# A change to a kernel

A Trainium2 kernel in raw Bass. Each change is traced through the code before it is run; then its result is given, and at the end why.

## The inputs

From the reference program:

~~~python
kernel_name = 'mk_decoder_preln_d1_seqx_r8_ec0aa5'
~~~

The reference program's inputs, by name, type and shape:

~~~text
x: float32 [2, 256, 256]
ctx_2048: float32 [2, 512, 256]
mask_BxS2_bk0: bool [2, 512]
L0_attn_Wq: float32 [256, 256]
L0_attn_bq: float32 [256]
L0_attn_Wk: float32 [256, 256]
L0_attn_bk: float32 [256]
L0_attn_Wv: float32 [256, 256]
L0_attn_bv: float32 [256]
L0_attn_Wo: float32 [256, 256]
L0_attn_bo: float32 [256]
L0_ffn_router_weight: float32 [16, 256]
L0_ffn_router_bias: float32 [16]
L0_ffn_gate_up_proj: float32 [16, 256, 512]
L0_ffn_gate_up_proj_bias: float32 [16, 512]
L0_ffn_down_proj: float32 [16, 256, 256]
L0_ffn_down_proj_bias: float32 [16, 256]
~~~

## The kernel

This version passes the check below. Parts that the changes do not touch are left out, as marked.

~~~python
from contextlib import ExitStack
import concourse.bass as bass
from concourse import mybir
F32 = mybir.dt.float32
F32R = mybir.dt.float32r
BF16 = mybir.dt.bfloat16
U8 = mybir.dt.uint8
ALU = mybir.AluOpType
ACT = mybir.ActivationFunctionType
AX = mybir.AxisListType
P = 128
B, S, D = 2, 256, 256
M = 512
H, DH = 16, 16
E, F = 16, 256
TOP_K = 4
T = B * S
NC = T // P
QC = S // P
KD = D // P
KM = M // P
HG = 4
NG = H // HG
G8 = P // DH
HP = 32
EPS = 1e-5
ALPHA, LIMIT = 1.702, 7.0
NEG = -1e30
GU = 2 * F * KD
DW = D * KD
def decoder_layer(nc, x_d, ctx_d, ctxT_d, wqkv_d, wo_d, params_d, rows_d, mask_d, dbias_d, we_d, out_d):
    ctx = ExitStack()
    with ctx:
        def sb(name, shape, dt=F32):
            return ctx.enter_context(nc.sbuf_tensor(name, shape, dt))
        def sem(name):
            return ctx.enter_context(nc.semaphore(name))
        PS = ctx.enter_context(nc.psum_tensor("PS", [P, 8, 512], F32))
# ... lines 39 to 42 left out
        wo = sb("wo", [P, KD, D])
# ... lines 44 to 51 left out
        routerT = params[:, 4 + 4 * E:].rearrange("p (k e) -> p k e", k=KD)
# ... lines 53 to 62 left out
        xb = sb("xb", [P, NC, D])
        xn = sb("xn", [P, NC, D])
        xT = sb("xT", [P, KD, T])
# ... lines 66 to 76 left out
        att = sb("att", [P, NC, D])
        attT = sb("attT", [P, KD, T])
        x2 = sb("x2", [P, NC, D])
        x3 = sb("x3", [P, NC, D])
        stats = sb("stats", [P, NC, 6])
        mv = sb("mv", [P, NC, 2])
# ... lines 83 to 110 left out
        XH = sb("XH", [P, KD, T], F32R)
        XL = sb("XL", [P, KD, T], F32R)
# ... lines 113 to 116 left out
        HH = [sb(f"HH{i}", [P, KD, T], F32R) for i in range(2)]
        HL = [sb(f"HL{i}", [P, KD, T], F32R) for i in range(2)]
# ... lines 119 to 121 left out
        gcl, sig, glu, upc, hid = (kblk[:, i // 2, 4 * (i % 2):4 * (i % 2) + 4, :].rearrange("p (m h) s -> p m (h s)", m=2)
                                   for i in range(5))
        acc = x3
        qkv_in = [sem(f"w{n}_in") for n in "qkv"]
        x_in, param_in, row_in, ctx_in, ctxT_in, wo_in, mask_in, dbias_in = (
# ... lines 127 to 130 left out
        dve_step = sem("dve_step")
        bn_done, stat_done, rstd_done, xn_done = sem("bn_done"), sem("stat_done"), sem("rstd_done"), sem("xn_done")
        lnT_done = sem("lnT_done")
        xT_done = [sem(f"xT_done{b}") for b in range(B)]
        attT_done = [sem(f"attT_done{b}") for b in range(B)]
        q_ps, k_ps, v_ps = sem("q_ps"), sem("k_ps"), sem("v_ps")
# ... lines 137 to 139 left out
        pt0_done, pt1_done, av_done, o_done = sem("pt0_done"), sem("pt1_done"), sem("av_done"), sem("o_done")
        back_done, att_done, proj_done = (sem(n) for n in ("back_done", "att_done", "proj_done"))
        pen_done, valid_ps, valid_done = sem("pen_done"), sem("valid_ps"), sem("valid_done")
        xs_done, xbias_done, xexp_done, xpT_done = sem("xs_done"), sem("xbias_done"), sem("xexp_done"), sem("xpT_done")
        xpt_done, xav_done, x3_done = sem("xpt_done"), sem("xav_done"), sem("x3_done")
        xh_done, xl_done = sem("xh_done"), sem("xl_done")
        logit_ps, dlog_done, elog_done, score_done = sem("logit_ps"), sem("dlog_done"), sem("elog_done"), sem("score_done")
        scoreT_ps, scoreT_done, dbias_ps = sem("scoreT_ps"), sem("scoreT_done"), sem("dbias_ps")
        whg_done, wlg_done, whd_done, wld_done = sem("whg_done"), sem("wlg_done"), sem("whd_done"), sem("wld_done")
        gu_done, gcl_done, upc_done, sig_done, glu_done = (
            sem(n) for n in ("gu_done", "gcl_done", "upc_done", "sig_done", "glu_done"))
        hid_done, hh_done, hl_done, y_done, acc_done = (
            sem(n) for n in ("hid_done", "hh_done", "hl_done", "y_done", "acc_done"))
        out_done = sem("out_done")
        XS_BANK, XT_BANK, XV_BANK = (7, 0, 4, 5), (1, 2, 6, 7), (3, 0, 4, 5)
        NV = 2 * B * NG
        TAIL = 2 * NG + 3
        block = ctx.enter_context(nc.Block())
        def wait(eng, s, value):
            if not isinstance(value, int) or value > 0:
                eng.wait_ge(s, value)
        def all_experts(eng, body):
            for e in (0, 1):
                body(e, e, 0)
            with eng.Fori(1, E // 2 - 1) as pair:
                for slot in (0, 1):
                    body(pair * 2 + slot, slot, pair)
            for e in (E - 2, E - 1):
                body(e, e % 2, e // 2)
# ... lines 169 to 171 left out
        def _(sp):
# ... lines 173 to 175 left out
            for e in range(2):
                sp.dma_start(raw_g[e][:, :], we_d[e, :, 0:GU]).then_inc(raw_g_in[e], 16)
                sp.dma_start(raw_w[e][:, :], we_d[e, :, GU:]).then_inc(raw_w_in[e], 16)
            sp.dma_start(wo[:, :, :], wo_d).then_inc(wo_in, 16)
            sp.dma_start(ctxT[:, :, :], ctxT_d).then_inc(ctxT_in, 16)
            sp.dma_start(ctx_sb[:, :, :], ctx_d.rearrange("b (c p) d -> p (b c) d", p=P)).then_inc(ctx_in, 16)
# ... lines 182 to 193 left out
        def _(pool):
            step = [0]
            def link(ins):
                step[0] += 1
                ins.then_inc(const_step, 1)
                pool.wait_ge(const_step, step[0])
            g = nc.gpsimd
            g.memset(warm[:, :], 0.0).then_inc(warm_done, 1)
            g.memset(half[:, :], -0.5)
            link(g.memset(ident[:, :], 0.0))
            g.affine_select(out=ident[:, :], in_=ident[:, :], compare_op=ALU.not_equal, fill=1.0, base=0,
                            pattern=[[-1, P]], channel_multiplier=1).then_inc(ident_done, 1)
            link(g.memset(causal[:, :], 0.0))
            link(g.affine_select(out=causal[:, :], in_=causal[:, :], compare_op=ALU.is_ge, fill=NEG, base=0,
                                 pattern=[[-1, P]], channel_multiplier=1))
            pool.wait_ge(ident_done, 1)
            g.tensor_copy(ident_bf[:, :], ident[:, :])
            link(g.memset(headmask[:, :], 1.0))
            link(g.affine_select(out=headmask[:, :], in_=headmask[:, :], compare_op=ALU.is_ge, fill=0.0, base=0,
                                 pattern=[[-DH, G8]], channel_multiplier=1))
            link(g.affine_select(out=headmask[:, :], in_=headmask[:, :], compare_op=ALU.is_ge, fill=0.0, base=DH - 1,
                                 pattern=[[DH, G8]], channel_multiplier=-1))
            g.memset(ones_bf[:, :], 1.0)
# ... lines 217 to 219 left out
            def rstds(n):
                rows_ = slice(0, NC) if n == 0 else slice((n - 1) % B * QC, (n - 1) % B * QC + QC)
                pool.wait_ge(stat_done, n + 1)
                g.tensor_tensor(rstd[:, rows_], ve[:, rows_], half[:, rows_], ALU.pow).then_inc(rstd_done, 1)
# ... lines 224 to 226 left out
            for c in range(NC):
                i = g.tensor_tensor(xb[:, c, :], x[:, c, :], bo_b, ALU.add)
            i.then_inc(const_done, 1)
            for k in range(KD):
# ... lines 231 to 234 left out
            def low_gate_up(e, slot):
                wait(pool, whg_done, e + 1)
                wait(pool, gu_done, (e - 1) * 4)
                g.tensor_tensor(WLg[slot][:, :, :, :].rearrange("p k g f -> p (k g f)"), raw_g[slot][:, :],
                                WHg[slot][:, :, :, :].rearrange("p k g f -> p (k g f)").bitcast(F32), ALU.subtract
                                ).then_inc(wlg_done, 1)
            def low_down(e, slot):
                wait(pool, whd_done, e + 1)
                wait(pool, y_done, (e - 1) * 2)
                g.tensor_tensor(WLd[slot][:, :, :].rearrange("p k d -> p (k d)"), raw_w[slot][:, :],
                                WHd[slot][:, :, :].rearrange("p k d -> p (k d)").bitcast(F32), ALU.subtract
                                ).then_inc(wld_done, 1)
# ... lines 247 to 251 left out
            def expert(e, slot, pair):
                for m in range(2):
                    pool.wait_ge(sig_done, e * 2 + (m + 1))
                    wait(pool, hid_done, e * 2 + (m - 1))
                    g.tensor_tensor(glu[:, m, :], gcl[:, m, :], sig[:, m, :], ALU.mult).then_inc(glu_done, 1)
                if not isinstance(e, int) or e + 2 < E:
                    low_gate_up(e + 2, slot)
                if not isinstance(e, int) or e + 1 < E:
                    low_down(e + 1, 1 - slot)
            all_experts(pool, expert)
        @block.scalar
        def _(act):
            a = nc.scalar
            act.dma_start(rows[:, :], rows_d.rearrange("(a n) -> a n", a=1).to_broadcast([P, 2 * D + E])).then_inc(row_in, 16)
            act.dma_start(params[:, :], params_d).then_inc(param_in, 16)
            act.dma_start(mask8[:, :], mask_d.rearrange("(a n) -> a n", a=1)).then_inc(mask_in, 16)
            act.dma_start(dbias[:, :], dbias_d).then_inc(dbias_in, 16)
            a.preload_act_table_set("natural_log_exp_and_others")
            act.wait_ge(lnT_done, 2)
            a.activation(xT[:, :, S:T], PS[:, 1, :].rearrange("p (k n) -> p k n", k=KD), ACT.Copy).then_inc(xT_done[1], 1)
            def high_gate_up(e, slot, pair):
                act.wait_ge(raw_g_in[slot], pair * 16 + 16)
                wait(act, gu_done, (e - 1) * 4)
                a.activation(WHg[slot][:, :, :, :].rearrange("p k g f -> p (k g f)"), raw_g[slot][:, :], ACT.Copy
                             ).then_inc(whg_done, 1)
            def high_down(e, slot, pair):
                act.wait_ge(raw_w_in[slot], pair * 16 + 16)
                wait(act, y_done, (e - 1) * 2)
                a.activation(WHd[slot][:, :, :].rearrange("p k d -> p (k d)"), raw_w[slot][:, :], ACT.Copy
                             ).then_inc(whd_done, 1)
            high_gate_up(0, 0, 0)
            high_down(0, 0, 0)
            high_gate_up(1, 1, 0)
            def exps(v):
                u, qc = divmod(v, 2)
                if v >= 2:
                    act.wait_ge(pT_done, v - 1)
                for h in range(HG):
                    if h % 2 == 0:
                        act.wait_ge(max_done, 3 * u + 1 + qc * (1 + h // 2))
                    if qc == 0:
                        i = a.activation(pr0[:, h, :], PS[:, 0, h * P:(h + 1) * P], ACT.Exp, bias=nmax[:, 0, h:h + 1])
# ... lines 294 to 297 left out
            def context_exp(c):
                act.wait_ge(xbias_done, c + 1)
                if c >= 2:
                    act.wait_ge(xpT_done, c - 1)
                a.activation(xp[c % 2], PS[:, XS_BANK[c], :], ACT.Exp, bias=xbias[:, c:c + 1], scale=D ** -0.5,
                             accum_out=xsum[:, c:c + 1]).then_inc(xexp_done, 1)
            def context_take(c):
                act.wait_ge(xpT_done, c + 1)
                if c >= 2:
                    act.wait_ge(xav_done, c - 1)
                a.activation(xpt[c % 2].rearrange("p h q -> p (h q)"), PS[:, XT_BANK[c], :], ACT.Copy
                             ).then_inc(xpt_done, 1)
            for v in range(NV + 2):
# ... lines 311 to 317 left out
                if 1 <= v <= NV and (v - 1) % 2 == 1:
                    w = v - 1
                    act.wait_ge(pT_done, w + 1)
                    if w >= 2:
                        act.wait_ge(av_done, w - 1)
                    a.activation(pt1[:, :, :, :].rearrange("p c h q -> p (c h q)"),
                                 PS[:, 4:6, :].rearrange("p b n -> p (b n)"), ACT.Copy).then_inc(pt1_done, 1)
                if v >= 2 and (v - 2) % 2 == 1:
                    u = (v - 2) // 2
                    b, hg = divmod(u, NG)
                    act.wait_ge(av_done, 2 * u + 2)
                    a.activation(osum[:, hg, b * S:(b + 1) * S], PS[:, 6, 0:S], ACT.Copy).then_inc(o_done, 1)
            context_take(1)
            def take_turned(dst, b, bank, n, done):
                act.wait_ge(lnT_done, n)
                a.activation(dst[:, :, b * S:(b + 1) * S], PS[:, bank, :].rearrange("p (k n) -> p k n", k=KD), ACT.Copy
                             ).then_inc(done, 1)
            def high_x(b):
                act.wait_ge(xT_done[b], 3)
                a.activation(XH[:, :, b * S:(b + 1) * S], xT[:, :, b * S:(b + 1) * S], ACT.Copy).then_inc(xh_done, 1)
            take_turned(attT, 1, 7, 5, attT_done[1])
            take_turned(xT, 1, 7, 6, xT_done[1])
            context_exp(2)
            take_turned(xT, 0, 1, 7, xT_done[0])
            context_exp(3)
            context_take(2)
            high_x(0)
            context_take(3)
            take_turned(xT, 1, 6, 8, xT_done[1])
            high_x(1)
            act.wait_ge(dlog_done, 1)
            a.activation(elog[:, :, :], dlog[:, :, :], ACT.Exp).then_inc(elog_done, 1)
            def expert(e, slot, pair):
                for m in range(2):
                    act.wait_ge(gcl_done, e * 2 + (m + 1))
                    wait(act, glu_done, e * 2 + (m - 1))
                    a.activation(sig[:, m, :], gcl[:, m, :], ACT.Sigmoid, scale=ALPHA).then_inc(sig_done, 1)
                def high(m):
                    act.wait_ge(hid_done, e * 2 + (m + 1))
                    wait(act, y_done, (e - 1) * 2)
                    a.activation(HH[slot][:, m, :], hid[:, m, :], ACT.Copy).then_inc(hh_done, 1)
                high(0)
                if not isinstance(e, int) or e + 2 < E:
                    high_gate_up(e + 2, slot, pair + 1)
                high(1)
                if not isinstance(e, int) or e + 1 < E:
                    high_down(e + 1, 1 - slot, pair + slot)
            all_experts(act, expert)
        @block.vector
        def _(dve):
            v_ = nc.vector
            step = [0]
            def link(ins):
                step[0] += 1
                ins.then_inc(dve_step, 1)
                dve.wait_ge(dve_step, step[0])
            def row_stats(src, c):
                v_.bn_stats(stats[:, c, :], src[:, c, :]).then_inc(bn_done, 1)
            def variances(n, chunks):
                dve.wait_ge(bn_done, NC if n == 0 else NC + n * QC)
                for c in chunks:
                    i = v_.bn_aggr(mv[:, c, :], stats[:, c, :])
                link(i)
                cs = slice(chunks[0], chunks[-1] + 1)
                v_.tensor_scalar(ve[:, cs], mv[:, cs, 1], EPS, None, ALU.add).then_inc(stat_done, 1)
            def normalise(src, n, chunks):
                dve.wait_ge(rstd_done, n + 1)
                for c in chunks:
                    v_.tensor_scalar(xn[:, c, :], src[:, c, :], mv[:, c, 0:1], rstd[:, c:c + 1], ALU.subtract, ALU.mult
                                     ).then_inc(xn_done, 1)
            dve.wait_ge(x_in, 16)
            for c in range(NC):
                row_stats(x, c)
            variances(0, range(NC))
            normalise(x, 0, range(NC))
            dve.wait_ge(lnT_done, 1)
            v_.tensor_copy(xT[:, :, 0:S], PS[:, 0, :].rearrange("p (k n) -> p k n", k=KD)).then_inc(xT_done[0], 1)
            dve.wait_ge(param_in, 16)
            v_.tensor_scalar(bup1[:, :, :], gub[:, :, 1, :], 1.0, None, ALU.add)
            dve.wait_ge(mask_in, 16)
            link(v_.tensor_copy(maskf[:, :], mask8[:, :]))
            v_.tensor_scalar(pen[:, :], maskf[:, :], -1.0, -NEG, ALU.add, ALU.mult).then_inc(pen_done, 1)
            v_.tensor_reduce(valid1[:, :], maskf[:, :].rearrange("p (b m) -> p b m", b=B), AX.X, ALU.max).then_inc(pen_done, 1)
            def take_keys(m):
                dve.wait_ge(k_ps, m + 1)
                v_.tensor_scalar(kT[:, m, :], PS[:, 4 + m, :], bk[:, m:m + 1], DH ** -0.25, ALU.add, ALU.mult
                                 ).then_inc(k_done, 1)
            def take_queries(m):
                dve.wait_ge(q_ps, m + 1)
                v_.tensor_scalar(qT[:, m, :], PS[:, 2 + m, :], bq[:, m:m + 1], DH ** -0.25, ALU.add, ALU.mult
                                 ).then_inc(q_done, 1)
            def separate_keys(k):
                dve.wait_ge(k_done, k + 1)
                for h in range(G8):
                    i = v_.tensor_scalar(kblk[:, k, h, :], kT[:, k, 0:S], headmask[:, h:h + 1], None, ALU.mult)
                i.then_inc(kblk_dve, 1)
# ... lines 414 to 420 left out
            def take_values(b):
                for c in range(b * QC, (b + 1) * QC):
                    dve.wait_ge(v_ps, c // 2 * 2 + 2)
                    v_.tensor_tensor(vp[:, c, :, 0:DH], PS[:, 6 + c // 2, (c % 2) * D:(c % 2 + 1) * D].rearrange("p (h d) -> p h d", d=DH),
                                     bv_b.rearrange("p (h d) -> p h d", d=DH), ALU.add).then_inc(v_done, 1)
            take_values(0)
            separate_keys(1)
            def outputs(b):
                dve.wait_ge(back_done, b + 1)
                heads = PS[:, 4:6, :].rearrange("p c (h i) -> p c h i", i=HP)
                link(v_.reciprocal(rsum[:, :, :], heads[:, :, :, DH]))
                for qc in range(QC):
                    v_.tensor_tensor(att[:, b * QC + qc, :].rearrange("p (h i) -> p h i", i=DH), heads[:, qc, :, 0:DH],
                                     rsum[:, qc, :].unsqueeze(2).to_broadcast([P, H, DH]), ALU.mult).then_inc(att_done, 1)
            def residual(b, bank):
                dve.wait_ge(proj_done, b + 1)
                for j in range(QC):
                    i = v_.tensor_tensor(x2[:, b * QC + j, :], PS[:, bank, j * D:(j + 1) * D], xb[:, b * QC + j, :], ALU.add)
                link(i)
                for j in range(QC):
                    row_stats(x2, b * QC + j)
            def context_max(c):
                dve.wait_ge(xs_done, c + 1)
                link(v_.tensor_reduce(xmax[:, c:c + 1], PS[:, XS_BANK[c], :], AX.X, ALU.max))
                v_.tensor_scalar(xbias[:, c:c + 1], xmax[:, c:c + 1], -(D ** -0.5), None, ALU.mult).then_inc(xbias_done, 1)
            def context_weight(c):
                dve.wait_ge(xexp_done, c + 1)
                link(v_.reciprocal(xrec[:, c:c + 1], xsum[:, c:c + 1]))
                link(v_.tensor_tensor(xrv[:, c:c + 1], xrec[:, c:c + 1], valid[:, c // QC:c // QC + 1], ALU.mult))
            def context_out(c):
                dve.wait_ge(xav_done, c + 1)
                v_.scalar_tensor_tensor(out=x3[:, c, :], in0=PS[:, XV_BANK[c], 0:D], scalar=xrv[:, c:c + 1],
                                        in1=x2[:, c, :], op0=ALU.mult, op1=ALU.add).then_inc(x3_done, 1)
            def context_stats(b):
                dve.wait_ge(x3_done, (b + 1) * QC)
                for j in range(QC):
                    row_stats(x3, b * QC + j)
            for v in range(NV + 2):
                if v == TAIL + 3:
                    normalise(x2, 1, (0, 1))
                if v == TAIL + 4:
                    dve.wait_ge(lnT_done, 4)
                    v_.tensor_copy(xT[:, :, 0:S], PS[:, 7, :].rearrange("p (k n) -> p k n", k=KD)).then_inc(xT_done[0], 1)
                if v < NV:
                    u = v // 2
                    if v >= 2:
                        dve.wait_ge(exp_done, v - 1)
                    if v % 2 == 0:
                        dve.wait_ge(sc_done, 3 * u + 1)
                        v_.tensor_reduce(nmax[:, 0, :], PS[:, 0, :].rearrange("p (h k) -> p h k", h=HG), AX.X, ALU.max,
                                         negate=True).then_inc(max_done, 1)
                    else:
                        for j in range(2):
                            dve.wait_ge(sc_done, 3 * u + 2 + j)
                            v_.tensor_reduce(nmax[:, 1, 2 * j:2 * j + 2], PS[:, 1 + j, :].rearrange("p (h k) -> p h k", h=2),
                                             AX.X, ALU.max, negate=True).then_inc(max_done, 1)
                if v == 1:
                    take_values(1)
                if 1 <= v <= NV and (v - 1) % 2 == 0:
                    w = v - 1
                    dve.wait_ge(pT_done, w + 1)
                    if w >= 2:
                        dve.wait_ge(av_done, w - 1)
                    v_.tensor_copy(pt0[:, :, :].rearrange("p h q -> p (h q)"), PS[:, 3, :]).then_inc(pt0_done, 1)
                if v == TAIL:
                    outputs(0)
                    dve.wait_ge(valid_ps, 1)
                    v_.tensor_copy(valid[:, :], PS[:, 7, 0:B]).then_inc(valid_done, 1)
                if v == TAIL + 1:
                    dve.wait_ge(lnT_done, 3)
                    v_.tensor_copy(attT[:, :, 0:S], PS[:, 7, :].rearrange("p (k n) -> p k n", k=KD)).then_inc(attT_done[0], 1)
                if v == TAIL + 2:
                    residual(0, 7)
                    variances(1, (0, 1))
                if v >= NV:
                    context_max(v - NV)
            dve.wait_ge(valid_done, 1)
            context_weight(0)
            context_weight(1)
            outputs(1)
            context_out(0)
            residual(1, 6)
            variances(2, (2, 3))
            normalise(x2, 2, (2, 3))
            context_out(1)
            context_stats(0)
            variances(3, (0, 1))
            normalise(x3, 3, (0, 1))
            context_max(2)
            context_max(3)
            context_weight(2)
            context_weight(3)
            def low_x(b):
                dve.wait_ge(xh_done, b + 1)
                half_ = slice(b * S, (b + 1) * S)
                v_.tensor_tensor(XL[:, :, half_], xT[:, :, half_], XH[:, :, half_].bitcast(F32), ALU.subtract).then_inc(xl_done, 1)
            low_x(0)
            context_out(2)
            context_out(3)
            context_stats(1)
            variances(4, (2, 3))
            normalise(x3, 4, (2, 3))
            low_x(1)
            dve.wait_ge(logit_ps, 1)
            link(v_.tensor_tensor(logits[:, :, :], PS[:, 7, 0:NC * E].rearrange("p (c e) -> p c e", e=E),
                                  rb_b.unsqueeze(1).to_broadcast([P, NC, E]), ALU.add))
            for c in range(NC):
                i = v_.max(top8[:, c, :], logits[:, c, :])
            link(i)
            kth = top8[:, :, TOP_K - 1:TOP_K].to_broadcast([P, NC, E])
            v_.tensor_tensor(dlog[:, :, :], logits[:, :, :], top8[:, :, 0:1].to_broadcast([P, NC, E]), ALU.subtract
                             ).then_inc(dlog_done, 1)
            v_.tensor_tensor(gt[:, :, :], logits[:, :, :], kth, ALU.is_gt)
            link(v_.tensor_tensor(eq[:, :, :], logits[:, :, :], kth, ALU.is_equal))
            link(v_.tensor_reduce(cnt[:, :], gt[:, :, :], AX.X, ALU.add))
            v_.tensor_scalar(need[:, :], cnt[:, :], -1.0, float(TOP_K), ALU.mult, ALU.add)
            for c in range(NC):
                i = v_.tensor_tensor_scan(rank[:, c, :], ones_f[:, :], eq[:, c, :], 0.0, ALU.mult, ALU.add)
            link(i)
            link(v_.tensor_tensor(within[:, :, :], rank[:, :, :], need[:, :].unsqueeze(2).to_broadcast([P, NC, E]), ALU.is_le))
            link(v_.tensor_tensor(sel_eq[:, :, :], eq[:, :, :], within[:, :, :], ALU.mult))
            link(v_.tensor_tensor(sel[:, :, :], sel_eq[:, :, :], gt[:, :, :], ALU.add))
            dve.wait_ge(elog_done, 1)
            link(v_.tensor_tensor(esel[:, :, :], elog[:, :, :], sel[:, :, :], ALU.mult))
            link(v_.tensor_reduce(etot[:, :], esel[:, :, :], AX.X, ALU.add))
            link(v_.reciprocal(erec[:, :], etot[:, :]))
            v_.tensor_tensor(score[:, :, :], esel[:, :, :], erec[:, :].unsqueeze(2).to_broadcast([P, NC, E]), ALU.mult
                             ).then_inc(score_done, 1)
            def weighted_sum(e, slot, chunks):
                for c in chunks:
                    if c % 2 == 0:
                        dve.wait_ge(y_done, e * 2 + (c // 2 + 1))
                    dve.wait_ge(acc_done, e * NC + (c + 1))
                    v_.scalar_tensor_tensor(out=acc[:, c, :], in0=PS[:, 4 + 2 * slot + c // 2, (c % 2) * D:(c % 2 + 1) * D],
                                            scalar=score[:, c, bass.ds(e, 1)], in1=acc[:, c, :], op0=ALU.mult, op1=ALU.add
                                            ).then_inc(acc_done, 1)
            def expert(e, slot, pair):
                def clamp_gate(m):
                    dve.wait_ge(gu_done, e * 4 + (2 * m + 1))
                    wait(dve, glu_done, e * 2 + (m - 1))
                    v_.tensor_scalar(gcl[:, m, :], PS[:, 2 * m, :], gub[:, bass.ds(e, 1), 0, m], LIMIT, ALU.add, ALU.min
                                     ).then_inc(gcl_done, 1)
                def clamp_up(m):
                    dve.wait_ge(gu_done, e * 4 + (2 * m + 2))
                    wait(dve, hid_done, e * 2 + (m - 1))
                    v_.tensor_scalar(upc[:, m, :], PS[:, 2 * m + 1, :], bup1[:, bass.ds(e, 1), m], 1.0 - LIMIT, ALU.add, ALU.max
                                     ).then_inc(upc_done, 1)
                def product(m):
                    dve.wait_ge(glu_done, e * 2 + (m + 1))
                    dve.wait_ge(upc_done, e * 2 + (m + 1))
                    wait(dve, hl_done, e * 2 + (m - 1))
                    v_.scalar_tensor_tensor(out=hid[:, m, :], in0=upc[:, m, :], scalar=1.0 + LIMIT, in1=glu[:, m, :],
                                            op0=ALU.min, op1=ALU.mult).then_inc(hid_done, 1)
                def low(m):
                    dve.wait_ge(hh_done, e * 2 + (m + 1))
                    v_.tensor_tensor(HL[slot][:, m, :], hid[:, m, :], HH[slot][:, m, :].bitcast(F32), ALU.subtract
                                     ).then_inc(hl_done, 1)
                clamp_gate(0)
                clamp_up(0)
                clamp_gate(1)
                if isinstance(e, int) and e == 0:
                    dve.wait_ge(scoreT_ps, 1)
                    v_.tensor_copy(scoreT[:, :], PS[0:E, 5, :]).then_inc(scoreT_done, 1)
                product(0)
                clamp_up(1)
                low(0)
                product(1)
                if isinstance(e, int) and e == 0:
                    low(1)
                    for c in range(NC):
                        dve.wait_ge(dbias_ps, c // 2 * 2 + 2)
                        v_.tensor_tensor(acc[:, c, :], PS[:, 6 + c // 2, (c % 2) * D:(c % 2 + 1) * D], x3[:, c, :], ALU.add
                                         ).then_inc(acc_done, 1)
                elif isinstance(e, int) and e == E - 1:
                    low(1)
                    weighted_sum(e - 1, 1 - slot, range(NC))
                else:
                    weighted_sum(e - 1, 1 - slot, (0, 1))
                    low(1)
                    weighted_sum(e - 1, 1 - slot, (2, 3))
# ... lines 601 to 603 left out
        def _(pe):
            t = nc.tensor
            def transposes(src, b, bank, ready, count):
                for j in range(QC):
                    pe.wait_ge(ready, count - QC + j + 1)
                    for k in range(KD):
                        i = t.transpose(PS[:, bank, (k * 2 + j) * P:(k * 2 + j + 1) * P],
                                        src[:, b * QC + j, k * P:(k + 1) * P], ident[:, :])
                i.then_inc(lnT_done, 1)
            pe.wait_ge(warm_done, 1)
            def keep_warm(bank, n):
                for _ in range(n):
                    t.matmul(PS[:, bank, :], warm[:, 0:P], warm[:, :], start=True, stop=True)
            keep_warm(7, 16)
            pe.wait_ge(ident_done, 1)
            for b in range(B):
                transposes(xn, b, b, xn_done, (b + 1) * QC)
            for b in range(B):
                pe.wait_ge(xT_done[b], 1)
            for j, bank, done in ((1, 4, k_ps), (0, 2, q_ps)):
                pe.wait_ge(qkv_in[j], 16)
                for m in range(KD):
                    for k in range(KD):
                        i = t.matmul(PS[:, bank + m, :], wqkv[:, j, k, m * P:(m + 1) * P], xT[:, k, :], start=(k == 0), stop=(k == KD - 1))
                    i.then_inc(done, 1)
            def project_values(b):
                for c in range(b * QC, (b + 1) * QC):
                    for k in range(KD):
                        i = t.matmul(PS[:, 6 + c // 2, (c % 2) * D:(c % 2 + 1) * D], xT[:, k, c * P:(c + 1) * P], wqkv[:, 2, k, :],
                                     start=(k == 0), stop=(k == KD - 1))
                    i.then_inc(v_ps, 1)
# ... lines 635 to 637 left out
            def scores(v):
                u, qc = divmod(v, 2)
                b, hg = divmod(u, NG)
                g, h0 = hg // 2, (hg % 2) * HG
                if b == 0:
                    pe.wait_ge(kblk_dve, g + 1)
                else:
                    pe.wait_ge(kblk_pool, g + 1)
                if v >= 2:
                    pe.wait_ge(exp_done, v - 1)
                q = qT[:, g, b * S + qc * P:b * S + (qc + 1) * P]
                keys = kblk[:, b * KD + g]
                if qc == 0:
                    out = PS[:, 0, :].rearrange("p (h k) -> p h k", h=HG)
                    t.matmul(out, q, keys[:, h0:h0 + HG, 0:P], start=True, stop=False)
                    t.matmul(out, ident_bf[:, :], causal[:, :].unsqueeze(1).to_broadcast([P, HG, P]), start=False, stop=True
                             ).then_inc(sc_done, 1)
                else:
                    for j in range(2):
                        out = PS[:, 1 + j, :].rearrange("p (h k) -> p h k", h=2)
                        t.matmul(out, q, keys[:, h0 + 2 * j:h0 + 2 * j + 2, :], start=True, stop=False)
                        t.matmul(out[:, :, P:S], ident_bf[:, :], causal[:, :].unsqueeze(1).to_broadcast([P, 2, P]),
                                 start=False, stop=True).then_inc(sc_done, 1)
# ... lines 661 to 689 left out
                        p = pt0[:, h, :] if qc == 0 else pt1[:, kc, h, :]
                        i = t.matmul(PS[HP * h:HP * (h + 1), 6, qc * P:(qc + 1) * P], vp[:, b * QC + kc, hg * HG + h, :], p,
                                     start=(kc == 0), stop=(kc == qc))
                i.then_inc(av_done, 1)
            def turn_back(b):
                u = (b + 1) * NG - 1
                pe.wait_ge(o_done, u + 1)
                pe.wait_ge(pt1_done, min(u + 2, B * NG))
                for qc in range(QC):
                    for hg in range(NG):
                        i = t.transpose(PS[:, 4 + qc, hg * P:(hg + 1) * P], osum[:, hg, b * S + qc * P:b * S + (qc + 1) * P], ident[:, :])
                i.then_inc(back_done, 1)
            def project(b, bank):
                pe.wait_ge(attT_done[b], 1)
                for j in range(QC):
                    c = b * QC + j
                    for k in range(KD):
                        i = t.matmul(PS[:, bank, j * D:(j + 1) * D], attT[:, k, c * P:(c + 1) * P], wo[:, k, :],
                                     start=(k == 0), stop=(k == KD - 1))
                i.then_inc(proj_done, 1)
            def context_scores(c):
                b = c // QC
                pe.wait_ge(xT_done[b], 2)
                for k in range(KD):
                    t.matmul(PS[:, XS_BANK[c], :], xT[:, k, c * P:(c + 1) * P], ctxT[:, b * KD + k, :], start=(k == 0), stop=False)
                t.matmul(PS[:, XS_BANK[c], :], ones_bf[:, :], pen[:, b * M:(b + 1) * M], start=False, stop=True
                         ).then_inc(xs_done, 1)
            def context_turn(c):
                pe.wait_ge(xexp_done, c + 1)
                for j in range(KM):
                    i = t.transpose(PS[:, XT_BANK[c], j * P:(j + 1) * P], xp[c % 2][:, j * P:(j + 1) * P], ident[:, :])
                i.then_inc(xpT_done, 1)
            def context_values(c):
                pe.wait_ge(xpt_done, c + 1)
                for j in range(KM):
                    i = t.matmul(PS[:, XV_BANK[c], 0:D], xpt[c % 2][:, j, :], ctx_sb[:, (c // QC) * KM + j, :],
                                 start=(j == 0), stop=(j == KM - 1))
                i.then_inc(xav_done, 1)
            for v in range(NV + 2):
                if v < NV:
                    scores(v)
                if v == 1:
                    project_values(1)
                if v == NV:
                    context_scores(1)
                if v == NV + 1:
                    context_turn(0)
                if 1 <= v <= NV:
                    turn(v - 1)
                if v >= 2:
                    values(v - 2)
                if v == TAIL:
                    turn_back(0)
                    pe.wait_ge(pen_done, 2)
                    t.matmul(PS[:, 7, 0:B], one1[:, :], valid1[:, :], start=True, stop=True).then_inc(valid_ps, 1)
                if v == TAIL + 1:
                    pe.wait_ge(valid_done, 1)
                    transposes(att, 0, 7, att_done, QC)
                if v == TAIL + 2:
                    pe.wait_ge(wo_in, 16)
                    project(0, 7)
                if v == TAIL + 3:
                    transposes(xn, 0, 7, xn_done, NC + QC)
                if v == TAIL + 4:
                    pe.wait_ge(ctxT_in, 16)
                    context_scores(0)
            context_turn(1)
            turn_back(1)
            pe.wait_ge(ctx_in, 16)
            context_values(0)
            transposes(att, 1, 7, att_done, NC)
            project(1, 6)
            context_values(1)
            transposes(xn, 1, 7, xn_done, NC + 2 * QC)
            context_scores(2)
            context_scores(3)
            transposes(xn, 0, 1, xn_done, NC + 3 * QC)
            context_turn(2)
            context_turn(3)
            context_values(2)
            context_values(3)
            def first_gate_up(b):
                pe.wait_ge(wlg_done, 1)
                pe.wait_ge(xl_done, b + 1)
                for m in range(2):
                    for part in range(2):
                        n = 0
                        for k in range(KD):
                            for w, xx in ((WHg, XH), (WHg, XL), (WLg, XH)):
                                i = t.matmul(PS[:, 2 * m + part, b * S:(b + 1) * S], w[0][:, k, part, m * P:(m + 1) * P],
                                             xx[:, k, b * S:(b + 1) * S], start=(n == 0), stop=(n == 3 * KD - 1))
                                n += 1
                        if b == B - 1:
                            i.then_inc(gu_done, 1)
            first_gate_up(0)
            transposes(xn, 1, 6, xn_done, NC + 4 * QC)
            for b in range(B):
                pe.wait_ge(xT_done[b], 3)
            for c in range(NC):
                for k in range(KD):
                    i = t.matmul(PS[:, 7, c * E:(c + 1) * E], xT[:, k, c * P:(c + 1) * P], routerT[:, k, :], start=(k == 0), stop=(k == KD - 1))
            i.then_inc(logit_ps, 1)
            first_gate_up(1)
            def gate_up(e, slot):
                pe.wait_ge(wlg_done, e + 1)
                for m in range(2):
                    for part in range(2):
                        wait(pe, gcl_done if part == 0 else upc_done, e * 2 + (m - 1))
                        n = 0
                        for k in range(KD):
                            for w, xx in ((WHg, XH), (WHg, XL), (WLg, XH)):
                                i = t.matmul(PS[:, 2 * m + part, :], w[slot][:, k, part, m * P:(m + 1) * P], xx[:, k, :],
                                             start=(n == 0), stop=(n == 3 * KD - 1))
                                n += 1
                        i.then_inc(gu_done, 1)
            def down(e, slot):
                if isinstance(e, int) and e == E - 1:
                    pe.wait_ge(gcl_done, e * 2 + 1)
                    keep_warm(0, 19)
                pe.wait_ge(hl_done, e * 2 + 2)
                pe.wait_ge(wld_done, e + 1)
# ... lines 811 to 824 left out
            def weighted_biases():
                pe.wait_ge(scoreT_done, 1)
                pe.wait_ge(dbias_in, 16)
                for c in range(NC):
                    t.matmul(PS[:, 6 + c // 2, (c % 2) * D:(c % 2 + 1) * D], scoreT[:, c * P:(c + 1) * P], dbias[:, :], start=True, stop=True
                             ).then_inc(dbias_ps, 1)
            def both(e, slot, pair):
                if not isinstance(e, int) or e + 1 < E:
                    gate_up(e + 1, 1 - slot)
                if isinstance(e, int) and e == 0:
                    weighted_biases()
                down(e, slot)
            all_experts(pe, both)
def kernel(**inputs):
# ... lines 839 to 842 left out
    def rows_in(w):
        return w.reshape(-1, P, w.shape[-1]).transpose(1, 0, 2)
    wqkv = np.stack([rows_in(a[f"L0_attn_W{n}"].T) for n in "qkv"], axis=1)
    wo = rows_in(a["L0_attn_Wo"].T)
    gub = a["L0_ffn_gate_up_proj_bias"].reshape(E, KD, P, 2).transpose(2, 0, 3, 1)
    params = np.concatenate([a["L0_attn_bq"].reshape(KD, P).T, a["L0_attn_bk"].reshape(KD, P).T, gub.reshape(P, -1),
# ... lines 849 to 853 left out
    arrays = {
        "x_d": a["x"], "ctx_d": a["ctx_2048"], "ctxT_d": ctxT, "wqkv_d": wqkv, "wo_d": wo, "params_d": params,
        "rows_d": rows, "mask_d": a["mask_BxS2_bk0"].reshape(-1), "dbias_d": a["L0_ffn_down_proj_bias"],
        "we_d": np.concatenate([gup, down], axis=2),
# ... lines 858 to 860 left out
    args = [nc.dram_tensor(n, v.shape, mybir.dt.from_np(v.dtype), kind="ExternalInput").ap() for n, v in arrays.items()]
    out = nc.dram_tensor("out_d", (B, S, D), F32, kind="ExternalOutput").ap()
# ... lines 863 to 866 left out
~~~

## The check

Each version is built for the chip and then run in the instruction-level simulator with its race detector on. The run must end, and the outputs must be finite and agree with the reference within bounds. A version can fail by a data race, a semaphore race, a deadlock, NaN or inf, wrong values, a read of memory that it has not written, or a refusal by the build. The simulator fills memory that was never written with NaN and refuses most reads of bytes that still belong to an earlier tile.

## Change 1, to the kernel above

~~~diff
--- before.py
+++ after.py
@@ -151,7 +151,7 @@
         hid_done, hh_done, hl_done, y_done, acc_done = (
             sem(n) for n in ("hid_done", "hh_done", "hl_done", "y_done", "acc_done"))
         out_done = sem("out_done")
-        XS_BANK, XT_BANK, XV_BANK = (7, 0, 4, 5), (1, 2, 6, 7), (3, 0, 4, 5)
+        XS_BANK, XT_BANK, XV_BANK = (7, 0, 4, 5), (1, 2, 6, 3), (3, 0, 4, 5)
         NV = 2 * B * NG
         TAIL = 2 * NG + 3
         block = ctx.enter_context(nc.Block())
@@ -332,19 +332,20 @@
                 act.wait_ge(lnT_done, n)
                 a.activation(dst[:, :, b * S:(b + 1) * S], PS[:, bank, :].rearrange("p (k n) -> p k n", k=KD), ACT.Copy
                              ).then_inc(done, 1)
-            def high_x(b):
-                act.wait_ge(xT_done[b], 3)
-                a.activation(XH[:, :, b * S:(b + 1) * S], xT[:, :, b * S:(b + 1) * S], ACT.Copy).then_inc(xh_done, 1)
+            def high_x(b, bank, n):
+                act.wait_ge(lnT_done, n)
+                a.activation(XH[:, :, b * S:(b + 1) * S], PS[:, bank, :].rearrange("p (k n) -> p k n", k=KD), ACT.Copy
+                             ).then_inc(xh_done, 1)
             take_turned(attT, 1, 7, 5, attT_done[1])
             take_turned(xT, 1, 7, 6, xT_done[1])
             context_exp(2)
             take_turned(xT, 0, 1, 7, xT_done[0])
             context_exp(3)
             context_take(2)
-            high_x(0)
+            high_x(0, 1, 7)
             context_take(3)
+            high_x(1, 6, 8)
             take_turned(xT, 1, 6, 8, xT_done[1])
-            high_x(1)
             act.wait_ge(dlog_done, 1)
             a.activation(elog[:, :, :], dlog[:, :, :], ACT.Exp).then_inc(elog_done, 1)
             def expert(e, slot, pair):
@@ -432,13 +433,10 @@
                 for qc in range(QC):
                     v_.tensor_tensor(att[:, b * QC + qc, :].rearrange("p (h i) -> p h i", i=DH), heads[:, qc, :, 0:DH],
                                      rsum[:, qc, :].unsqueeze(2).to_broadcast([P, H, DH]), ALU.mult).then_inc(att_done, 1)
-            def residual(b, bank):
-                dve.wait_ge(proj_done, b + 1)
-                for j in range(QC):
-                    i = v_.tensor_tensor(x2[:, b * QC + j, :], PS[:, bank, j * D:(j + 1) * D], xb[:, b * QC + j, :], ALU.add)
-                link(i)
-                for j in range(QC):
-                    row_stats(x2, b * QC + j)
+            def residual(b, j, place):
+                dve.wait_ge(proj_done, b * QC + j + 1)
+                link(v_.tensor_tensor(x2[:, b * QC + j, :], place, xb[:, b * QC + j, :], ALU.add))
+                row_stats(x2, b * QC + j)
             def context_max(c):
                 dve.wait_ge(xs_done, c + 1)
                 link(v_.tensor_reduce(xmax[:, c:c + 1], PS[:, XS_BANK[c], :], AX.X, ALU.max))
@@ -451,16 +449,12 @@
                 dve.wait_ge(xav_done, c + 1)
                 v_.scalar_tensor_tensor(out=x3[:, c, :], in0=PS[:, XV_BANK[c], 0:D], scalar=xrv[:, c:c + 1],
                                         in1=x2[:, c, :], op0=ALU.mult, op1=ALU.add).then_inc(x3_done, 1)
-            def context_stats(b):
-                dve.wait_ge(x3_done, (b + 1) * QC)
-                for j in range(QC):
-                    row_stats(x3, b * QC + j)
+            def context_stats(c):
+                dve.wait_ge(x3_done, c + 1)
+                row_stats(x3, c)
             for v in range(NV + 2):
                 if v == TAIL + 3:
                     normalise(x2, 1, (0, 1))
-                if v == TAIL + 4:
-                    dve.wait_ge(lnT_done, 4)
-                    v_.tensor_copy(xT[:, :, 0:S], PS[:, 7, :].rearrange("p (k n) -> p k n", k=KD)).then_inc(xT_done[0], 1)
                 if v < NV:
                     u = v // 2
                     if v >= 2:
@@ -474,6 +468,9 @@
                             dve.wait_ge(sc_done, 3 * u + 2 + j)
                             v_.tensor_reduce(nmax[:, 1, 2 * j:2 * j + 2], PS[:, 1 + j, :].rearrange("p (h k) -> p h k", h=2),
                                              AX.X, ALU.max, negate=True).then_inc(max_done, 1)
+                if v == TAIL + 4:
+                    dve.wait_ge(lnT_done, 4)
+                    v_.tensor_copy(xT[:, :, 0:S], PS[:, 7, :].rearrange("p (k n) -> p k n", k=KD)).then_inc(xT_done[0], 1)
                 if v == 1:
                     take_values(1)
                 if 1 <= v <= NV and (v - 1) % 2 == 0:
@@ -490,7 +487,9 @@
                     dve.wait_ge(lnT_done, 3)
                     v_.tensor_copy(attT[:, :, 0:S], PS[:, 7, :].rearrange("p (k n) -> p k n", k=KD)).then_inc(attT_done[0], 1)
                 if v == TAIL + 2:
-                    residual(0, 7)
+                    dve.wait_ge(proj_done, QC)
+                    for j in range(QC):
+                        residual(0, j, PS[:, 7, j * D:(j + 1) * D])
                     variances(1, (0, 1))
                 if v >= NV:
                     context_max(v - NV)
@@ -499,29 +498,32 @@
             context_weight(1)
             outputs(1)
             context_out(0)
-            residual(1, 6)
+            for j in range(QC):
+                residual(1, j, PS[:, (6, 4)[j], 0:D])
             variances(2, (2, 3))
             normalise(x2, 2, (2, 3))
             context_out(1)
             context_stats(0)
+            context_stats(1)
             variances(3, (0, 1))
             normalise(x3, 3, (0, 1))
             context_max(2)
             context_max(3)
             context_weight(2)
             context_weight(3)
-            def low_x(b):
+            def low_x(b, bank):
                 dve.wait_ge(xh_done, b + 1)
                 half_ = slice(b * S, (b + 1) * S)
-                v_.tensor_tensor(XL[:, :, half_], xT[:, :, half_], XH[:, :, half_].bitcast(F32), ALU.subtract).then_inc(xl_done, 1)
-            low_x(0)
+                v_.tensor_tensor(XL[:, :, half_], PS[:, bank, :].rearrange("p (k n) -> p k n", k=KD), XH[:, :, half_].bitcast(F32), ALU.subtract).then_inc(xl_done, 1)
+            low_x(0, 1)
             context_out(2)
+            context_stats(2)
             context_out(3)
-            context_stats(1)
+            context_stats(3)
             variances(4, (2, 3))
             normalise(x3, 4, (2, 3))
-            low_x(1)
-            dve.wait_ge(logit_ps, 1)
+            low_x(1, 6)
+            dve.wait_ge(logit_ps, B)
             link(v_.tensor_tensor(logits[:, :, :], PS[:, 7, 0:NC * E].rearrange("p (c e) -> p c e", e=E),
                                   rb_b.unsqueeze(1).to_broadcast([P, NC, E]), ALU.add))
             for c in range(NC):
@@ -699,14 +701,14 @@
                     for hg in range(NG):
                         i = t.transpose(PS[:, 4 + qc, hg * P:(hg + 1) * P], osum[:, hg, b * S + qc * P:b * S + (qc + 1) * P], ident[:, :])
                 i.then_inc(back_done, 1)
-            def project(b, bank):
+            def project(b, places):
                 pe.wait_ge(attT_done[b], 1)
                 for j in range(QC):
                     c = b * QC + j
                     for k in range(KD):
-                        i = t.matmul(PS[:, bank, j * D:(j + 1) * D], attT[:, k, c * P:(c + 1) * P], wo[:, k, :],
+                        i = t.matmul(places[j], attT[:, k, c * P:(c + 1) * P], wo[:, k, :],
                                      start=(k == 0), stop=(k == KD - 1))
-                i.then_inc(proj_done, 1)
+                    i.then_inc(proj_done, 1)
             def context_scores(c):
                 b = c // QC
                 pe.wait_ge(xT_done[b], 2)
@@ -725,11 +727,20 @@
                     i = t.matmul(PS[:, XV_BANK[c], 0:D], xpt[c % 2][:, j, :], ctx_sb[:, (c // QC) * KM + j, :],
                                  start=(j == 0), stop=(j == KM - 1))
                 i.then_inc(xav_done, 1)
+            def logits_of(b):
+                pe.wait_ge(xT_done[b], 3)
+                for c in range(b * QC, (b + 1) * QC):
+                    for k in range(KD):
+                        i = t.matmul(PS[:, 7, c * E:(c + 1) * E], xT[:, k, c * P:(c + 1) * P], routerT[:, k, :],
+                                     start=(k == 0), stop=(k == KD - 1))
+                i.then_inc(logit_ps, 1)
             for v in range(NV + 2):
                 if v < NV:
                     scores(v)
                 if v == 1:
                     project_values(1)
+                if v == TAIL + 4:
+                    transposes(xn, 0, 7, xn_done, NC + QC)
                 if v == NV:
                     context_scores(1)
                 if v == NV + 1:
@@ -747,9 +758,7 @@
                     transposes(att, 0, 7, att_done, QC)
                 if v == TAIL + 2:
                     pe.wait_ge(wo_in, 16)
-                    project(0, 7)
-                if v == TAIL + 3:
-                    transposes(xn, 0, 7, xn_done, NC + QC)
+                    project(0, [PS[:, 7, j * D:(j + 1) * D] for j in range(QC)])
                 if v == TAIL + 4:
                     pe.wait_ge(ctxT_in, 16)
                     context_scores(0)
@@ -758,13 +767,17 @@
             pe.wait_ge(ctx_in, 16)
             context_values(0)
             transposes(att, 1, 7, att_done, NC)
-            project(1, 6)
+            keep_warm(4, 4)
+            project(1, [PS[:, 6, 0:D], PS[:, 4, 0:D]])
             context_values(1)
+            keep_warm(5, 7)
             transposes(xn, 1, 7, xn_done, NC + 2 * QC)
+            keep_warm(5, 4)
             context_scores(2)
             context_scores(3)
             transposes(xn, 0, 1, xn_done, NC + 3 * QC)
             context_turn(2)
+            logits_of(0)
             context_turn(3)
             context_values(2)
             context_values(3)
@@ -783,12 +796,7 @@
                             i.then_inc(gu_done, 1)
             first_gate_up(0)
             transposes(xn, 1, 6, xn_done, NC + 4 * QC)
-            for b in range(B):
-                pe.wait_ge(xT_done[b], 3)
-            for c in range(NC):
-                for k in range(KD):
-                    i = t.matmul(PS[:, 7, c * E:(c + 1) * E], xT[:, k, c * P:(c + 1) * P], routerT[:, k, :], start=(k == 0), stop=(k == KD - 1))
-            i.then_inc(logit_ps, 1)
+            logits_of(1)
             first_gate_up(1)
             def gate_up(e, slot):
                 pe.wait_ge(wlg_done, e + 1)
~~~

### Trace

1. The diff in order.
 - `XT_BANK[3]` goes from 7 to 3.
 - ACT: `high_x` reads PSUM banks 1 and 6 instead of `xT`, and `high_x(1)` moves ahead of the last `take_turned`.
 - DVE: `residual` works per chunk on `proj_done`; `context_stats` works per chunk; the `xT` copy at `TAIL + 4` moves below the maxima.
 - DVE: `residual(1, j)` reads banks 6 and 4; `low_x` reads banks 1 and 6; `logit_ps` is awaited at 2.
 - PE: `project` takes places and increments per `j`; `logits_of(b)` is split; transposes no. 4 move to v=15; `keep_warm` is added on banks 4, 5, 5.

2. Constants: NC=4, QC=2, KD=2, NG=4, NV=16, TAIL=11, so v runs 0..17 and TAIL+4=15.

3. Does `proj_done` still count right? `project(0)` gives 1, 2 and `project(1)` gives 3, 4. DVE first waits 2, so both halves of bank 7 are written before it reads. `residual(1,0)` waits 3 and reads bank 6 while PE may write j=1 into bank 4. The banks are different, so no collision arises.

4. Transposes at v=15. PE issues `scores(15)`, then waits `xn_done` 5 and 6, supplied by `normalise(x2, 1, (0, 1))` at DVE v=14. DVE at v=15 first waits `exp_done` 14 and `sc_done` 23 and 24, which `scores(15)` gives, then `lnT_done` 4. PE's `context_scores(0)` later in v=15 waits `xT_done[0]` 2, which that copy gives. DVE's next wait, `pT_done` 15, needs `turn(14)`, issued after the transposes and before `context_scores(0)`. No cycle shows; the inside of `turn`, `values` and `exps` is partly left out. The `lnT_done` numbering 1..8 keeps its sequence.

5. `bn_done`: 4 at first, 6 after `residual(0, j)`, 8 after `residual(1, j)`, 10 after `context_stats(0)` and `(1)`, 12 after `(2)` and `(3)`. `variances(n)` waits 4+2n, giving 6, 8, 10, 12. Each stats row waits on its own `x3_done` c+1, and each `residual` is linked before `row_stats`.

6. `keep_warm(4, 4)` overwrites bank 4. Who reads it last? `outputs(1)` reads banks 4 and 5; `transposes(att, 1, 7, att_done, NC)` has waited `att_done` 4. Closed, and the same wait covers bank 5 for the other two calls. `project(1)` then starts bank 4 with `start=True`. `context_scores(2)` rewrites bank 4 only after `xT_done[1]` 2, which follows `lnT_done` 6, `xn_done` 8 and `residual(1,1)`. No `keep_warm` value is read.

7. Bank 3 for `context_turn(3)`. Its last reader is `context_out(0)`. The turn waits `xexp_done` 4, hence `xbias_done` 4, issued after `context_stats(0)` waited `x3_done` 1. `first_gate_up(0)` next writes bank 3, but `context_values(3)` has waited `xpt_done` 4, so `context_take(3)` has read.

8. Bank 7 for `logits_of(0)`. It held transposes no. 6, read by `take_turned(xT, 1, 7, 6)`; `context_scores(2)` waited that increment. `logits_of(0)` fills columns 0:32 and `logits_of(1)` 32:64. A later `start` clears bits, not data, and the first groups are closed. DVE waits `logit_ps` 2, so it cannot read beside a PE write. Nothing else writes bank 7 between, since `XT_BANK[3]` left it.

9. Does `logits_of(0)` between the two turns block? It needs `xT_done[0]` 3, from `take_turned(xT, 0, 1, 7)`, which follows only `context_exp(2)` and `lnT_done` 7. ACT's `context_take(2)` needs `xpT_done` 3 from `context_turn(2)`, already issued. DVE's `low_x(0)` waits `xh_done` 1, after `context_take(2)`. `context_turn(3)` needs `context_exp(3)`, which precedes that take. No cycle.

10. Bank 1 for `high_x(0)` and `low_x(0)`: ACT runs `take_turned` first, then `high_x`; DVE waits `xh_done` 1. `first_gate_up(0)` waits `xl_done` 1 before writing bank 1, and PE has also seen `xT_done[0]` 3. Layout (k, j, P) equals `p (k n)`. ACT reading fp32 PSUM is legal, and `low_x` has one PSUM input and one SBUF input.

11. Bank 6 for b=1. `transposes(xn, 1, 6)` follows `context_values(2)`, which waited `xpt_done` 3, so the take of bank 6 is done. ACT waits `lnT_done` 8, runs `high_x(1, 6, 8)` and increments `xh_done` to 2, then runs `take_turned(xT, 1, 6, 8)`, reading bank 6 again. DVE's `low_x(1, 6)` waits only `xh_done` 2 and reads bank 6. The order is the reverse of b=0: the two reads are unordered and likely overlap. The Trainium skill's page "PSUM — Partial Sum Buffer" says ScalarE and VectorE reading one bank and quadrant at once collide, read against read included. As memory access it is read with read, and no value can differ by order. Whether the race detector counts such a pair is not shown.

12. Later writes to bank 6: `weighted_biases` waits `scoreT_done`, which follows `low_x(1)` on DVE and, through `logit_ps` 2, `xT_done[1]` 3. So both reads are ordered before the next write. `first_gate_up(1)` waits `xl_done` 2, and XH and XL hold the same split as before.

13. Weighing. Counts, write hazards and waits all close. The riskiest new access is the pair of reads of bank 6 in step 11; its ordering against writes is closed by `pe.wait_ge(scoreT_done, 1)`, but read beside read stays open. If the detector enforces bank exclusivity for reads, the failure is a data race there. The forecast leans to a pass, with that as the main alternative.

Verdict before the run: it passes the check (chance of passing: 62 in 100).

### Result

The version failed with a data race.

~~~text
PsumBankConflict: PSUM bank conflict (core 0): DVE READ(PS) and the earlier Activation READ(PS) both use PSUM bank 6, partitions 0-31, and nothing orders them: the earlier instruction is Activation instruction #102 and engine DVE is only synchronized with Activation instructions through #101.
Prior Instruction I-468 : ACT Activation wait:S[lnT_done]>=8 out=[dt.float32@xT_set+256:[[1024, 128], [512, 2], [1, 256]]] in=[dt.float32@PS_set+3072:[[4096, 128], [1, 512]], 0, 1, 0] func=ActivationFunctionType.Copy  update:S[xT_done1]++1
Current Instruction I-880 : DVE TensorTensor wait:S[xh_done]>=2 out=[dt.float32r@XL_set+256:[[1024, 128], [512, 2], [1, 256]]] in=[dt.float32@PS_set+3072:[[4096, 128], [1, 512]], dt.float32@XH_set+256:[[1024, 128], [512, 2], [1, 256]]] op=AluOpType.subtract  update:S[xl_done]++1
~~~

## Trying a fix

Step 11 found it. I-468 is `take_turned(xT, 1, 6, 8, xT_done[1])`, Activation #102; I-880 is `low_x(1, 6)`, whose `xh_done` 2 covers only #101, `high_x(1, 6, 8)`. Swapping these calls makes `xh_done` 2 follow both ScalarE reads, as for b=0.

~~~diff
--- before.py
+++ after.py
@@ -345,6 +345,6 @@
             high_x(0, 1, 7)
             context_take(3)
+            take_turned(xT, 1, 6, 8, xT_done[1])
             high_x(1, 6, 8)
-            take_turned(xT, 1, 6, 8, xT_done[1])
             act.wait_ge(dlog_done, 1)
             a.activation(elog[:, :, :], dlog[:, :, :], ACT.Exp).then_inc(elog_done, 1)
~~~

The increment that `low_x(1, 6)` awaits now comes from the later ScalarE read of bank 6, so both reads precede the DVE read. No count changes, and both calls wait only for `lnT_done` 8, so no wait cycle is added. The matching order at bank 1 drew no message before this one. What remains is a conflict hidden later in the run, above all near the left-out lines of `down`. Chance of passing: 90 in 100.

The patched version passed the check.

The run confirms that swapping the two calls clears the conflict and that the rest passes the check; the patched version was not run on a chip. It cures the fault: `low_x(1, 6)` starts after both ScalarE reads of bank 6, and both halves of the split still read PSUM. The split for b=1 now follows the copy to `xT`, so that part of the change's reordering is given up. Bank 1 already had this order.

## Why change 1 failed

The deciding rule stands in the message and in the Trainium skill's page "PSUM — Partial Sum Buffer": two engines on one bank and quadrant collide, reads included. Before the change `low_x` read `xT` in SBUF, so DVE did not touch bank 6 there. That page measured ScalarE reading beside VectorE reading on trn2: status 1004 and mostly wrong data. A run on a chip would meet this collision whenever the two reads overlap.

The trace in hindsight. Step 11 found the exact pair, quoted the page's rule with "read against read included", and then set it aside: "no value can differ by order" and "Whether the race detector counts such a pair is not shown". The first is false: the cited page says colliding readers mostly get wrong data, so values can differ. The second is true of the printed check, but the page calls the overlap a hardware error, which was reason enough to follow the pair to a failure. Step 13 rightly said that `pe.wait_ge(scoreT_done, 1)` closes only the ordering against writes and that read beside read stays open; its mistake was to lean to a pass all the same. Step 12's claim that "both reads are ordered before the next write" holds, but it does not bear on the fault. The patched version keeps the new PSUM reads and passes, so the order of the two ACT calls was the fault, not the move to PSUM.

To carry over. When a change moves an SBUF read to the PSUM bank it was copied from, check that every other engine's access to the same bank and quadrant, reads included, is ordered before or after the new read, and compare the order in each copy of the sequence.
